# A change to a kernel

A Trainium2 kernel in raw Bass. Each change is traced through the code before it is run; then its result is given, and at the end why.

## The inputs

The reference program's inputs, by name, type and shape:

~~~text
x: float32 [6250, 256]
src: int32 [100000]
dst: int32 [100000]
edge_weight: float32 [100000]
L0_gnn_centers: float32 [64]
L0_gnn_widths: float32 [64]
L0_gnn_rbf_w1: float32 [64, 64]
L0_gnn_rbf_b1: float32 [64]
L0_gnn_rbf_w2: float32 [64, 64]
L0_gnn_rbf_b2: float32 [64]
L0_gnn_filt_w1: float32 [64, 256]
L0_gnn_filt_b1: float32 [256]
L0_gnn_filt_w2: float32 [256, 256]
L0_gnn_filt_b2: float32 [256]
L0_gnn_filt_w3: float32 [256, 256]
L0_gnn_filt_b3: float32 [256]
L0_gnn_node_w: float32 [256, 256]
L0_gnn_node_b: float32 [256]
L0_gnn_ln_g: float32 [256]
L0_gnn_ln_b: float32 [256]
L0_gnn_gate_w: float32 [256, 256]
L0_gnn_gate_b: float32 [256]
~~~

## The kernel

This version passes the check below. Parts that the changes do not touch are left out, as marked.

~~~python
from contextlib import ExitStack
import numpy as np
import concourse.bass as bass
from concourse import mybir
P = 128
HID = 256
R = 64
N_NODES = 6250
N_EDGES = 100000
G_T = 5
G_ROWS = G_T * P
N_GROUPS = 10
N_PAD = N_GROUPS * G_ROWS
DUMP = N_PAD
T_ROWS = N_PAD + P
TILE = P
CHUNK = 4 * TILE
SUPER = 2 * CHUNK
N_SUPER = -(-N_EDGES // SUPER)
N_SUPER += N_SUPER % 2
N_CHUNK = 2 * N_SUPER
E_PAD = N_SUPER * SUPER
E_COLS = E_PAD // P
N_TAB = 2
CUTOFF = 10.0
EPS_W = 1e-05
EPS_LN = 1e-05
ROUND = 1.5 * 2.0 ** 23
# ... lines 29 to 32 left out
ALU = mybir.AluOpType
ACT = mybir.ActivationFunctionType
AX_X = mybir.AxisListType.X
def build(nc, x, src_cols, src_rows, dst_cols, dist, centers, widths, w1, b1, w2t, b2, f1, fb1,
          f2, fb2, f3, fb3, node_w, node_b, ln_g, ln_b, gate_w, gate_b, out):
    with ExitStack() as ctx:
        def sb(name, shape, dt=F32):
            return ctx.enter_context(nc.sbuf_tensor(name, shape, dt))
        def ps(name):
            return ctx.enter_context(nc.psum_tensor(name, [P, 512], F32))
        def sem(name):
            return ctx.enter_context(nc.semaphore(name))
        hn_tab = nc.dram_tensor("hn_tab", [N_PAD, HID], F32).ap()
        agg = [nc.dram_tensor(f"agg{i}", [T_ROWS, HID], F32).ap() for i in range(N_TAB)]
        env_d = nc.dram_tensor("env_d", [E_PAD], F32).ap()
        w1_sb = sb("w1_sb", [P, P])
        w2t_sb = sb("w2t_sb", [R, P])
        f1_sb = sb("f1_sb", [R, HID])
        w23_sb = sb("w23_sb", [P, HID])
        w23_p = [sb(f"w23_p{i}", [P, HID], F32R) for i in range(2)]
        f2_p = [sb(f"f2_p{i}", [P, 2, HID], F32R) for i in range(2)]
        f3_p = [sb(f"f3_p{i}", [P, 2, HID], F32R) for i in range(2)]
        f2_sb = sb("f2_sb", [P, 2, HID])
        f3_sb = sb("f3_sb", [P, 2, HID])
        nw_sb = sb("nw_sb", [P, 2, HID])
        gw_sb = sb("gw_sb", [P, 2, HID])
        b1_sb = sb("b1_sb", [P, 1])
        b2_sb = sb("b2_sb", [R, 1])
        fb1_sb = sb("fb1_sb", [P, 2])
        b23_sb = sb("b23_sb", [P, 2])
        fb2_sb = sb("fb2_sb", [P, 2])
        same_lo = sb("same_lo", [P, 8, P])
        b3_rows = same_lo[0:96, 0:6, :].rearrange("p (k a) e -> p k (a e)", k=3)
        b3_bf = sb("b3_bf", [96, 3, HID], BF16)
        b3_parts = sb("b3_parts", [96, HID], BF16)
# ... lines 68 to 75 left out
        ident = sb("ident", [P, P])
        lower = sb("lower", [P, P])
        dump_i = sb("dump_i", [P, 1], I32)
        dump_f = sb("dump_f", [P, 1])
# ... lines 80 to 82 left out
        ev = [stage[:, (i + 1) * E_COLS:(i + 2) * E_COLS] for i in range(3)]
        a1 = stage[:, 0:CHUNK]
        a2 = [stage[:, (1 + m) * CHUNK:(2 + m) * CHUNK] for m in range(2)]
        a3 = [stage[:, (3 + m) * CHUNK:(4 + m) * CHUNK] for m in range(2)]
        xg = [sb(f"xg{i}", [P, G_T, HID]) for i in range(2)]
        hg = [sb(f"hg{i}", [P, G_T, HID]) for i in range(2)]
# ... lines 89 to 91 left out
        st2 = [sb(f"st2{i}", [P, G_T, 2]) for i in range(2)]
        var_e = sb("var_e", [P, G_T])
        seed = sb("seed", [P, G_T], I32)
        yy = sb("yy", [P, G_T])
        rstd = [sb(f"rstd{i}", [P, G_T]) for i in range(4)]
        rows = sb("rows", [P, 16, 2 * HID])
        hn_g = [[rows[:, 4 * i + j, :] for j in range(4)] for i in range(2)]
        summed = [[rows[:, 8 + 4 * i + j, :] for j in range(4)] for i in range(2)]
        rows_flat = rows[:].rearrange("p a n -> p (a n)")
        tab = [[rows_flat[:, (N_TAB * i + k) * G_T * HID:(N_TAB * i + k + 1) * G_T * HID].rearrange("p (t h) -> p t h", t=G_T)
                for k in range(N_TAB)] for i in range(2)]
        d_bc = [sb(f"d_bc{i}", [P, CHUNK]) for i in range(2)]
        e_bc = [sb(f"e_bc{i}", [P, CHUNK]) for i in range(2)]
        src_r = [sb(f"src_r{i}", [P, SUPER], I32) for i in range(2)]
        src_c = [sb(f"src_c{i}", [P, 8], I32) for i in range(2)]
        dst_c = [sb(f"dst_c{i}", [P, 8], I32) for i in range(2)]
        u = [sb(f"u{i}", [P, CHUNK]) for i in range(2)]
        usq = [sb(f"usq{i}", [P, CHUNK]) for i in range(2)]
        rbf = [sb(f"rbf{i}", [P, CHUNK]) for i in range(2)]
        r_in = [sb(f"r_in{i}", [P, CHUNK]) for i in range(2)]
        a1_p = [[sb(f"a1_p{i}{j}", [P, CHUNK], F32R) for j in range(2)] for i in range(2)]
        same = [sb(f"same{i}", [P, 8, P]) for i in range(2)]
        n_before = sb("n_before", [P, 8])
        is_dup = sb("is_dup", [P, 8])
        to_dump = sb("to_dump", [P, 8])
        src_f = sb("src_f", [P, 8])
        target = [sb(f"target{i}", [P, 8], I32) for i in range(2)]
        a2_p = [[sb(f"a2_p{i}{j}", [P, 2, CHUNK], F32R) for j in range(2)] for i in range(2)]
        a3_p = [[sb(f"a3_p{i}{j}", [P, 2, CHUNK], F32R) for j in range(2)] for i in range(2)]
        msg = [[sb(f"msg{i}_{j}", [P, 2, HID]) for j in range(2)] for i in range(2)]
        z1 = ps("z1")
        z2 = [ps("z2a"), ps("z2b")]
        z3 = [ps("z3a"), ps("z3b")]
        wps = [ps("wa"), ps("wb")]
        cps = ps("cps")
        w1_clear = sem("w1_clear")
        wts_in = sem("wts_in")
        bc_in = sem("bc_in")
        dist_in = sem("dist_in")
        p_step = sem("p_step")
        pool_pass = sem("pool_pass")
        ve_pass = sem("ve_pass")
        p_const = sem("p_const")
        x_in = [sem("x_in0"), sem("x_in1")]
# ... lines 136 to 166 left out
        u_ready = sem("u_ready")
        sq_ready = sem("sq_ready")
        exp_ready = sem("exp_ready")
        r_ready = sem("r_ready")
        z1_ready = sem("z1_ready")
        a1_ready = sem("a1_ready")
        z2_ready = sem("z2_ready")
        a2_ready = sem("a2_ready")
        z3_ready = sem("z3_ready")
        a3_ready = sem("a3_ready")
        lo1_ready = sem("lo1_ready")
        lo2_ready = sem("lo2_ready")
        lo3_ready = sem("lo3_ready")
        part_ready = sem("part_ready")
        w_ready = sem("w_ready")
        msg_ready = sem("msg_ready")
        same_ready = sem("same_ready")
        lo_ready = sem("lo_ready")
        cnt_ready = sem("cnt_ready")
        dup_ready = sem("dup_ready")
        dump_ready = sem("dump_ready")
        tgt_ready = sem("tgt_ready")
        c_ready = sem("c_ready")
        sum_ready = sem("sum_ready")
        N_WTS = 17
        N_BC = 4
        LN_STEPS = 14
# ... lines 194 to 196 left out
        agg_v = [a[0:N_PAD, :].rearrange("(g p t) h -> g p t h", p=P, t=G_T) for a in agg]
        dist_ch = dist.rearrange("(c a e) -> c a e", a=1, e=CHUNK)
        env_ch = env_d.rearrange("(c a e) -> c a e", a=1, e=CHUNK)
        srow_v = src_rows.rearrange("(s a e) -> s a e", a=1, e=SUPER)
        def row(v, n=P):
            return v.rearrange("(a n) -> a n", a=1).to_broadcast([n, v.shape[0]])
        def col(v):
            return v.rearrange("(n a) -> n a", a=1)
        def per_tile(v, n=G_T):
            return v[:].rearrange("p (a h) -> p a h", a=1).to_broadcast([P, n, HID])
        def count(engine, semaphore, n):
            if not isinstance(n, int) or n > 0:
                engine.wait_ge(semaphore, n)
        def node_loop(eng, step, extra):
            for g in range(2):
                step(g, g // 2, g % 2)
            with eng.Fori(1, N_GROUPS // 2) as it:
                for half in range(2):
                    step(it * 2 + half, it, half)
            for g in range(N_GROUPS, N_GROUPS + extra):
                step(g, g // 2, g % 2)
        def edge_loop(eng, step, extra):
            for t in range(8):
                step(t, t // 4, t % 4)
            with eng.Fori(2, N_CHUNK // 4 - 1) as it:
                for k in range(4):
                    step(it * 4 + k, it, k)
            for t in range(N_CHUNK - 4, N_CHUNK + extra):
                step(t, t // 4, t % 4)
        TERMS = ((0, 0), (0, 1), (1, 0))
        def exists(c, last=N_CHUNK):
            return not isinstance(c, int) or 0 <= c < last
        block = ctx.enter_context(nc.Block())
        @block.sync
        def _(sp):
            sp.dma_start(dist_c, dist.rearrange("(p c) -> p c", p=P)).then_inc(dist_in, 16)
            def weights():
                for dst, src in ((nb_bc[:], node_b), (lg_bc[:], ln_g), (lb_bc[:], ln_b), (gb_bc[:], gate_b)):
                    sp.dma_start(dst, row(src)).then_inc(bc_in, 16)
                sp.wait_ge(w1_clear, 1)
                for dst, src in ((w1_sb[0:R, 0:R], w1), (w1_sb[R:P, R:P], w1),
                                 (w2t_sb[:], w2t), (f1_sb[:], f1),
                                 (f2_sb[:], f2.rearrange("(k p) n -> p k n", p=P)),
                                 (f3_sb[:], f3.rearrange("(k p) n -> p k n", p=P)),
                                 (nw_sb[:], node_w.rearrange("(k p) n -> p k n", p=P)),
                                 (gw_sb[:], gate_w.rearrange("(k p) n -> p k n", p=P)),
                                 (b1_sb[0:R, :], col(b1)), (b1_sb[R:P, :], col(b1)),
                                 (b2_sb[:], col(b2)),
                                 (fb1_sb[:], fb1), (fb2_sb[:], fb2),
                                 (b3_rows[:, 0, :], row(fb3, 96)),
                                 (cen_sb[0:R, :], col(centers)), (cen_sb[R:P, :], col(centers)),
                                 (wid_sb[:], widths)):
                    sp.dma_start(dst, src).then_inc(wts_in, 16)
            def nodes(g, n, half):
                if exists(g, N_GROUPS):
                    count(sp, h_ready, g - 1)
                    sp.dma_start(xg[half][:], x_v[g]).then_inc(x_in[half], 16)
                if isinstance(g, int) and g == 0:
                    weights()
                if exists(g - 1, N_GROUPS):
                    sp.wait_ge(h_ready, g)
                    sp.dma_start(agg_v[0][g - 1], hg[1 - half][:]).then_inc(h_out[1 - half], 16)
                if exists(g - 2, N_GROUPS):
                    sp.wait_ge(hn_ready, g - 1)
                    sp.dma_start(hn_v[g - 2], og[half][:]).then_inc(hn_out[half], 16)
# ... lines 262 to 265 left out
            def distances(s, q):
                count(sp, r_ready, s - 1)
                for half in range(2):
                    part = slice(half * R, half * R + R)
                    sp.dma_start(d_bc[q][part, :], dist_ch[s * 2 + half].to_broadcast([R, CHUNK])).then_inc(d_in[q], 16)
                    sp.dma_start(e_bc[q][part, :], env_ch[s * 2 + half].to_broadcast([R, CHUNK])).then_inc(d_in[q], 16)
            def indices(s, q):
                count(sp, tgt_ready, s - 1)
                count(sp, msg_ready, s * 4 - 4)
                sp.dma_start(src_r[q][:], srow_v[s].to_broadcast([P, SUPER])).then_inc(idx_in[q], 16)
                sp.dma_start(src_c[q][:], src_cols[s]).then_inc(idx_in[q], 16)
                sp.dma_start(dst_c[q][:], dst_cols[s]).then_inc(idx_in[q], 16)
            def two(n):
                for q in range(2):
                    distances(n * 2 + q, q)
                if not isinstance(n, int) or n > 0:
                    indices(n * 2 - 1, 1)
                indices(n * 2, 0)
# ... lines 284 to 288 left out
            for i in range(N_TAB):
                sp.wait_ge(scat[i], 16 * N_SUPER * 8 // N_TAB)
            def last(g, n, half):
                if exists(g, N_GROUPS):
                    count(sp, out_ready, g - 1)
                    for i in range(N_TAB):
                        sp.dma_start(tab[half][i], agg_v[i][g]).then_inc(tab_in[half], 16)
                    sp.dma_start(xg[half][:], x_v[g]).then_inc(tab_in[half], 16)
                if exists(g - 1, N_GROUPS):
                    sp.wait_ge(out_ready, g)
                    sp.dma_start(out_v[g - 1], og[1 - half][:]).then_inc(out_st[1 - half], 16)
# ... lines 300 to 303 left out
        def _(pool):
            pool.memset(w1_sb[:], 0.0).then_inc(w1_clear, 1)
            pool.memset(ident[:], 0.0).then_inc(p_step, 1)
            pool.memset(lower[:], 1.0).then_inc(p_step, 1)
            pool.iota(dump_i[:], pattern=[[0, 1]], base=DUMP, channel_multiplier=1).then_inc(p_step, 1)
            for i in range(N_TAB):
# ... lines 310 to 326 left out
            def gather(s, n, q, j):
                pool.indirect_dma_start(
                    out=hn_g[q][j // 2][:, (j % 2) * HID:(j % 2 + 1) * HID], out_offset=None, in_=hn_tab,
                    in_offset=bass.IndirectOffsetOnAxis(ap=dst_c[q][:, j:j + 1], axis=0),
                ).then_inc(gath[q][j // 2], 16)
            def scatter(s, n, q, j):
                i = j % N_TAB
                per = 8 // N_TAB
                if j % 2 == 0:
                    pool.wait_ge(sum_ready, s * 4 + j // 2 + 1)
                if j == 0:
                    pool.wait_ge(tgt_ready, s + 1)
# ... lines 339 to 345 left out
            def superchunk(s, n, q):
                if exists(s, N_SUPER):
                    pool.wait_ge(idx_in[q], 48 * (n + 1))
                if isinstance(s, int) and s == 2:
                    for half in range(2):
                        pool.wait_ge(h_out[half], 16 * N_GROUPS // 2)
                for j in range(8):
                    if exists(s, N_SUPER):
                        if j % 2 == 0:
                            count(pool, msg_ready, s * 4 - 8 + j // 2 + 1)
                            if not isinstance(s, int):
                                pool.sem_inc(pool_pass, 1)
                        gather(s, n, q, j)
                    if exists(s - 2, N_SUPER):
                        scatter(s - 2, n - 1, q, j)
            for s in range(4):
                superchunk(s, s // 2, s % 2)
            with pool.Fori(2, N_SUPER // 2) as it:
                for q in range(2):
                    superchunk(it * 2 + q, it, q)
            for s in range(N_SUPER, N_SUPER + 2):
                superchunk(s, s // 2, s % 2)
        @block.scalar
        def _(act):
            def transposed(g, half, ready, prev_used, done):
                act.wait_ge(ready, g + 1)
                count(act, prev_used, g - 1)
                flat = hT[half][:].rearrange("p t k n -> p (t k n)")
                for b, bank in enumerate((z1, z2[0], z2[1])):
                    n = min(512, G_T * HID - 512 * b)
                    i = act.activation(flat[:, 512 * b:512 * b + n], bank[:, 0:n], ACT.Copy)
                i.then_inc(done, 1)
            act.wait_ge(v_small, 1)
            act.wait_ge(v_env, 4)
            act.activation(ev[1], ev[0], ACT.Sin, bias=half_pi[:], scale=-2.0 * np.pi).then_inc(a_env, 1)
            node_loop(act, lambda g, n, half: transposed(g, half, t_ready, np_ready, hT_ready), 0)
            def squares(s, q):
                act.wait_ge(u_ready, s + 1)
                act.activation(usq[q][:], u[q][:], ACT.Square).then_inc(sq_ready, 1)
            def exps(s, q):
                act.wait_ge(sq_ready, s + 1)
                count(act, r_ready, s - 1)
                act.activation(rbf[q][:], usq[q][:], ACT.Exp, scale=-0.5).then_inc(exp_ready, 1)
            def silu1(s, q):
                act.wait_ge(z1_ready, s + 1)
                count(act, z2_ready, s * 4 - 4)
                count(act, lo1_ready, s)
                act.activation(a1, z1[:], ACT.Silu, bias=b1_sb[:])
                act.activation(a1_p[q][0][:], z1[:], ACT.Silu, bias=b1_sb[:]).then_inc(a1_ready, 1)
            def step(t, n, k):
                if exists(t):
                    for m in range(2):
                        act.wait_ge(z2_ready, t * 2 + m + 1)
                        if m == 0:
                            count(act, z3_ready, t * 2 - 2)
                        count(act, lo2_ready, t * 2 - 1 + m)
                        act.activation(a2[m], z2[m][:], ACT.Silu, bias=b23_sb[:, m:m + 1])
                        act.activation(a2_p[k % 2][0][:, m, :], z2[m][:], ACT.Silu, bias=b23_sb[:, m:m + 1]).then_inc(a2_ready, 1)
                if k % 2 == 1:
                    s = n * 2 + (k + 1) // 2
                    if exists(s, N_SUPER):
                        silu1(s, (k + 1) // 2 % 2)
                c = t - 3
                q = ((k + 1) // 2) % 2
                def take_sums(pair):
                    if exists(c):
                        act.wait_ge(c_ready, c * 2 + pair + 1)
                        h = (k + 1) % 2
                        slot = 2 * h + pair
                        for i in range(N_TAB):
                            count(act, scat[i], (c * 2 + pair - 7) * (32 // N_TAB))
                        act.activation(summed[q][slot], cps[:], ACT.Copy).then_inc(sum_ready, 1)
                if exists(t - 1):
                    for m in range(2):
                        act.wait_ge(z3_ready, (t - 1) * 2 + m + 1)
                        if m == 0:
                            count(act, w_ready, t * 2 - 4)
                        count(act, lo3_ready, t * 2 - 3 + m)
                        act.activation(a3[m], z3[m][:], ACT.Silu, bias=fb2_sb[:, m:m + 1])
                        act.activation(a3_p[(k + 1) % 2][0][:, m, :], z3[m][:], ACT.Silu, bias=fb2_sb[:, m:m + 1]).then_inc(a3_ready, 1)
                for pair in range(2):
                    take_sums(pair)
                if k == 1 and exists(n * 2 + 2, N_SUPER):
                    for i in range(2):
                        squares(n * 2 + 2 + i, i)
                    for i in range(2):
                        exps(n * 2 + 2 + i, i)
            for q in range(2):
                squares(q, q)
            for q in range(2):
                exps(q, q)
            silu1(0, 0)
            edge_loop(act, step, 3)
            def last(g, n, half):
                if exists(g, N_GROUPS):
                    transposed(g, half, ft_ready, gp_ready, fnT_ready)
                    act.wait_ge(gz_ready, g + 1)
                    act.activation(tab[half][0], og[half][:], ACT.Sigmoid).then_inc(sg_ready, 1)
            node_loop(act, last, 0)
        @block.tensor
        def _(pe):
            pe.wait_ge(wts_in, 16 * N_WTS)
            nc.tensor.matmul(z3[0][:, 0:HID], w2t_sb[:], f1_sb[:], start=True, stop=True)
            for m in range(2):
                i = nc.tensor.matmul(z3[1][:, m:m + 1], f1_sb[:, m * P:(m + 1) * P], b2_sb[:], start=True, stop=True)
            i.then_inc(fuse_mm, 1)
            pe.wait_ge(p_const, 2)
            pe.wait_ge(fuse_v, 2)
            def group(g, src, half, ready, tr, trT, prod, prod_used, w):
                pe.wait_ge(ready, g + 1)
                count(pe, trT, g)
                for x_ in range(2 * G_T):
                    bank = (z1, z2[0], z2[1])[x_ // 4]
                    i = nc.tensor.transpose(bank[:, (x_ % 4) * P:(x_ % 4 + 1) * P],
                                            src[half][:, x_ // 2, (x_ % 2) * P:(x_ % 2 + 1) * P], ident[:])
                i.then_inc(tr, 1)
                pe.wait_ge(trT, g + 1)
                count(pe, prod_used, g)
                for t in range(G_T):
                    bank = (z3[0], z3[1], wps[0])[t // 2]
                    for kk in range(2):
                        i = nc.tensor.matmul(bank[:, (t % 2) * HID:(t % 2 + 1) * HID], hT[half][:, t, kk, :], w[:, kk, :],
                                             start=kk == 0, stop=kk == 1)
                i.then_inc(prod, 1)
            node_loop(pe, lambda g, n, half: group(g, hg, half, h_ready, t_ready, hT_ready, np_ready, hn_ready, nw_sb), 0)
            def layer1(s, q):
                pe.wait_ge(r_ready, s + 1)
                if isinstance(s, int) and s == 0:
                    pe.wait_ge(hT_ready, N_GROUPS)
                count(pe, a1_ready, s)
                nc.tensor.matmul(z1[:], w1_sb[:], r_in[q][:], start=True, stop=True).then_inc(z1_ready, 1)
            def step(t, n, k):
                if exists(t):
                    h = k % 2
                    part = slice(h * R, h * R + R)
                    q = k // 2
                    if h == 0:
                        pe.wait_ge(a1_ready, n * 2 + q + 1)
                        pe.wait_ge(lo1_ready, n * 2 + q + 1)
                    for m in range(2):
                        count(pe, a2_ready, t * 2 - 1 + m)
                        for x_, (wi, ai) in enumerate(TERMS):
                            i = nc.tensor.matmul(z2[m][:], w23_p[wi][part, m * P:(m + 1) * P], a1_p[q][ai][part, :],
                                                 start=x_ == 0, stop=x_ == 2)
                        i.then_inc(z2_ready, 1)
                if k % 2 == 1:
                    s = n * 2 + (k + 1) // 2
                    if exists(s, N_SUPER):
                        layer1(s, (k + 1) // 2 % 2)
                c = t - 3
                q3 = ((k + 1) // 2) % 2
                h3 = (k + 1) % 2
                def add_equal(pair):
                    if not exists(c):
                        return
                    pe.wait_ge(msg_ready, c * 2 + pair + 1)
                    if pair == 0 and h3 == 0:
                        pe.wait_ge(same_ready, n * 2 + (k + 1) // 2 - 1)
                    count(pe, sum_ready, c * 2 + pair)
                    for i2 in range(2):
                        i = nc.tensor.matmul(cps[:, i2 * HID:(i2 + 1) * HID], same[q3][:, h3 * 4 + pair * 2 + i2, :],
                                             msg[h3][pair][:, i2, :], start=True, stop=True)
                    i.then_inc(c_ready, 1)
                if exists(t - 1):
                    c1 = (k + 1) % 2
                    pe.wait_ge(a2_ready, t * 2)
                    pe.wait_ge(lo2_ready, t * 2)
                    for m in range(2):
                        count(pe, a3_ready, t * 2 - 3 + m)
                        for kk in range(2):
                            for x_, (wi, ai) in enumerate(TERMS):
                                i = nc.tensor.matmul(z3[m][:], f2_p[wi][:, kk, m * P:(m + 1) * P], a2_p[c1][ai][:, kk, :],
                                                     start=kk + x_ == 0, stop=kk + x_ == 3)
                        i.then_inc(z3_ready, 1)
                c2 = k % 2
                for pair in range(2):
                    add_equal(pair)
                    if exists(t - 2):
                        if pair == 0:
                            pe.wait_ge(a3_ready, t * 2 - 2)
                            pe.wait_ge(lo3_ready, t * 2 - 2)
                        count(pe, msg_ready, t * 2 - 5 + pair)
                        for i2 in range(2):
                            tile = pair * 2 + i2
                            o = wps[pair][:, i2 * HID:(i2 + 1) * HID]
                            nc.tensor.matmul(o, ones_bf[:], b3_parts[:], start=True, stop=False)
                            for kk in range(2):
                                for x_, (ai, wi) in enumerate(TERMS):
                                    i = nc.tensor.matmul(o, a3_p[c2][ai][:, kk, tile * P:(tile + 1) * P], f3_p[wi][:, kk, :],
                                                         start=False, stop=kk + x_ == 3)
                        i.then_inc(w_ready, 1)
            layer1(0, 0)
            pe.wait_ge(hn_ready, N_GROUPS)
            pe.wait_ge(part_ready, 6)
            edge_loop(pe, step, 3)
            pe.wait_ge(sum_ready, 2 * N_CHUNK)
            node_loop(pe, lambda g, n, half: group(g, hg, half, fn_ready, ft_ready, fnT_ready, gp_ready, gz_ready, gw_sb), 0)
        @block.vector
        def _(ve):
            V = nc.vector
# ... lines 546 to 548 left out
            ve.wait_ge(dist_in, 16)
            V.tensor_scalar(ev[0], dist_c, 0.5 / CUTOFF, ROUND, ALU.mult, ALU.add).then_inc(v_env, 1)
            ve.wait_ge(v_env, 1)
            V.tensor_scalar(ev[1], ev[0], -ROUND, None, ALU.add).then_inc(v_env, 1)
            ve.wait_ge(v_env, 2)
            V.scalar_tensor_tensor(ev[2], dist_c, 0.5 / CUTOFF, ev[1], ALU.mult, ALU.subtract).then_inc(v_env, 1)
            ve.wait_ge(v_env, 3)
            V.scalar_tensor_tensor(ev[0], ev[2], -1.0, ev[2], ALU.mult, ALU.max).then_inc(v_env, 1)
            ve.wait_ge(v_env, 4)
            V.tensor_scalar(ev[2], dist_c, CUTOFF, 0.5, ALU.is_lt, ALU.mult).then_inc(v_env, 1)
            ve.wait_ge(a_env, 1)
            ve.wait_ge(v_env, 5)
            V.scalar_tensor_tensor(ev[0], ev[1], 1.0, ev[2], ALU.add, ALU.mult).then_inc(env_ok, 1)
            def layernorm(g, half, src, dst, wait, base):
                for t in range(G_T):
# ... lines 564 to 574 left out
                ve.wait_ge(ln_step, base + 4)
                V.tensor_scalar(rstd[0][:].bitcast(I32), seed[:], -1.0, float(0x5F3759DF), ALU.mult, ALU.add).then_inc(ln_step, 1)
                for k in range(3):
                    ve.wait_ge(ln_step, base + 5 + 3 * k)
                    V.scalar_tensor_tensor(yy[:], rstd[k][:], -0.5, rstd[k][:], ALU.mult, ALU.mult).then_inc(ln_step, 1)
                    ve.wait_ge(ln_step, base + 6 + 3 * k)
                    V.tensor_tensor(yy[:], yy[:], var_e[:], ALU.mult).then_inc(ln_step, 1)
                    ve.wait_ge(ln_step, base + 7 + 3 * k)
                    V.scalar_tensor_tensor(rstd[k + 1][:], yy[:], 1.5, rstd[k][:], ALU.add, ALU.mult).then_inc(ln_step, 1)
                ve.wait_ge(ln_step, base + LN_STEPS)
                for t in range(G_T):
                    i = V.tensor_scalar(dst[:, t, :], src[:, t, :], st2[half][:, t, 0:1], rstd[3][:, t:t + 1], ALU.subtract, ALU.mult)
                return i
            def nodes(g, n, half):
# ... lines 589 to 595 left out
                if exists(g - 1, N_GROUPS):
# ... lines 597 to 600 left out
                    count(ve, hn_out[1 - half], (n - 1 + half) * 16)
                    for b, bank in enumerate((z3[0], z3[1], wps[0])):
                        w = min(2, G_T - 2 * b)
                        i = V.tensor_tensor(o[:, 2 * b:2 * b + w, :], bank[:, 0:w * HID].rearrange("p (a h) -> p a h", h=HID),
                                            per_tile(nb_bc, w), ALU.add)
                    i.then_inc(hn_ready, 1)
            def small_weights():
                ve.wait_ge(wts_in, 16 * N_WTS)
                V.scalar_tensor_tensor(rw_sb[:], wid_sb[:], -1.0, wid_sb[:], ALU.mult, ALU.max).then_inc(v_small, 1)
                ve.wait_ge(v_small, 4)
                V.tensor_scalar(rw_sb[:], rw_sb[:], EPS_W, None, ALU.add).then_inc(v_small, 1)
                ve.wait_ge(v_small, 5)
                V.reciprocal(rw_sb[:], rw_sb[:]).then_inc(v_small, 1)
                V.tensor_copy(b3_bf[:, 0, :], b3_rows[:, 0, :]).then_inc(b3_step, 1)
                for k in range(2):
                    ve.wait_ge(b3_step, 2 * k + 1)
                    V.tensor_tensor(b3_rows[:, k + 1, :], b3_rows[:, k, :], b3_bf[:, k, :], ALU.subtract).then_inc(b3_step, 1)
                    ve.wait_ge(b3_step, 2 * k + 2)
                    V.tensor_copy(b3_bf[:, k + 1, :], b3_rows[:, k + 1, :]).then_inc(b3_step, 1)
                ve.wait_ge(b3_step, 5)
                for k in range(3):
                    V.tensor_copy(b3_parts[32 * k:32 * k + 1, :], b3_bf[32 * k:32 * k + 1, k, :]).then_inc(b3_step, 1)
                ve.wait_ge(fuse_mm, 1)
                V.tensor_copy(w23_sb[:], z3[0][:, 0:HID]).then_inc(fuse_v, 1)
                V.tensor_tensor(b23_sb[:], z3[1][:, 0:2], fb1_sb[:], ALU.add).then_inc(fuse_v, 1)
                ve.wait_ge(p_step, 3)
                V.tensor_copy(dump_f[:], dump_i[:]).then_inc(v_small, 1)
                ve.wait_ge(p_const, 2)
                ve.wait_ge(v_small, 7)
                ve.wait_ge(b3_step, 8)
            def weight_parts():
                ve.wait_ge(fuse_v, 2)
                for x_, (whole, parts) in enumerate(((w23_sb, w23_p), (f2_sb, f2_p), (f3_sb, f3_p))):
                    V.tensor_copy(parts[0][:], whole[:]).then_inc(part_ready, 1)
                    ve.wait_ge(part_ready, 2 * x_ + 1)
                    V.tensor_tensor(parts[1][:], whole[:], parts[0][:].bitcast(F32), ALU.subtract).then_inc(part_ready, 1)
            small_weights()
            node_loop(ve, nodes, 1)
            weight_parts()
            def scaled(s, n, q):
                ve.wait_ge(d_in[q], 64 * (n + 1))
                count(ve, sq_ready, s - 1)
                V.tensor_scalar(u[q][:], d_bc[q][:], cen_sb[:], rw_sb[:], ALU.subtract, ALU.mult).then_inc(u_ready, 1)
            def basis(s, q):
                ve.wait_ge(exp_ready, s + 1)
                count(ve, z1_ready, s - 1)
                V.tensor_tensor(r_in[q][:], rbf[q][:], e_bc[q][:], ALU.mult).then_inc(r_ready, 1)
            def targets(s, n, q):
                ve.wait_ge(idx_in[q], 48 * (n + 1))
                count(ve, c_ready, s * 4 - 4)
                sc = src_c[q][:]
                V.tensor_tensor(same[q][:], src_r[q][:].rearrange("p (j e) -> p j e", j=8),
                                sc.rearrange("p (j a) -> p j a", a=1).to_broadcast([P, 8, P]), ALU.is_equal).then_inc(same_ready, 1)
                V.tensor_scalar(to_dump[:], sc, -1.0, dump_f[:], ALU.mult, ALU.add).then_inc(dump_ready, 1)
                ve.wait_ge(same_ready, s + 1)
                V.tensor_tensor(same_lo[:], same[q][:], lower[:].rearrange("p (a e) -> p a e", a=1).to_broadcast([P, 8, P]),
                                ALU.mult).then_inc(lo_ready, 1)
                ve.wait_ge(lo_ready, s + 1)
                V.tensor_reduce(n_before[:], same_lo[:], AX_X, ALU.add).then_inc(cnt_ready, 1)
                ve.wait_ge(cnt_ready, s + 1)
                ve.wait_ge(dump_ready, s + 1)
                V.scalar_tensor_tensor(is_dup[:], n_before[:], 1.0, to_dump[:], ALU.min, ALU.mult).then_inc(dup_ready, 1)
                ve.wait_ge(dup_ready, s + 1)
                for i in range(N_TAB):
                    count(ve, scat[i], (s - 1) * (16 * 8 // N_TAB))
                V.tensor_tensor(target[q][:], is_dup[:], sc, ALU.add).then_inc(tgt_ready, 1)
            def rest1(s, q):
                ve.wait_ge(a1_ready, s + 1)
                count(ve, z2_ready, s * 4 - 4)
                V.tensor_tensor(a1_p[q][1][:], a1, a1_p[q][0][:].bitcast(F32), ALU.subtract).then_inc(lo1_ready, 1)
            def rest(c, k, ready, a, a_p, read, done):
                for m in range(2):
                    ve.wait_ge(ready, c * 2 + m + 1)
                    if m == 0:
                        count(ve, read, c * 2 - 2)
                    V.tensor_tensor(a_p[k % 2][1][:, m, :], a[m], a_p[k % 2][0][:, m, :].bitcast(F32),
                                    ALU.subtract).then_inc(done, 1)
            def messages(c, n, k):
                s_half = k % 2
                q = (k % 4) // 2
                n2 = n + (k - k % 4) // 4
                for pair in range(2):
                    ve.wait_ge(w_ready, c * 2 + pair + 1)
                    ve.wait_ge(gath[q][s_half * 2 + pair], 32 * (n2 + 1))
                    count(ve, c_ready, c * 2 - 3 + pair)
                    V.tensor_tensor(msg[s_half][pair][:].rearrange("p a h -> p (a h)"), wps[pair][:],
                                    hn_g[q][s_half * 2 + pair], ALU.mult).then_inc(msg_ready, 1)
            def step(t, n, k):
                if k == 1 and exists(n * 2 + 2, N_SUPER):
                    for i in range(2):
                        scaled(n * 2 + 2 + i, n + 1, i)
                if exists(t):
                    rest(t, k, a2_ready, a2, a2_p, z3_ready, lo2_ready)
                if k % 2 == 1 and exists(n * 2 + (k + 1) // 2, N_SUPER):
                    rest1(n * 2 + (k + 1) // 2, (k + 1) // 2 % 2)
                if k == 2 and exists(n * 2 + 2, N_SUPER):
                    for i in range(2):
                        basis(n * 2 + 2 + i, i)
                if exists(t - 1):
                    rest(t - 1, k + 1, a3_ready, a3, a3_p, w_ready, lo3_ready)
                if exists(t - 2):
                    messages(t - 2, n, k - 2)
                if k % 2 == 0:
                    s = n * 2 + k // 2 - 1
                    if exists(s, N_SUPER):
                        targets(s, n - 1 + k // 2, (k // 2 + 1) % 2)
            for s in range(2):
# ... lines 708 to 712 left out
            def gated(g, n, half):
                for b, bank in enumerate((z3[0], z3[1], wps[0])):
                    w = min(2, G_T - 2 * b)
                    if b == 0:
                        ve.wait_ge(gp_ready, g + 1)
                        count(ve, out_st[half], 16 * n)
                    i = V.tensor_tensor(og[half][:, 2 * b:2 * b + w, :], bank[:, 0:w * HID].rearrange("p (a h) -> p a h", h=HID),
                                        per_tile(gb_bc, w), ALU.add)
                i.then_inc(gz_ready, 1)
            def finished(g, n, half):
                ve.wait_ge(sg_ready, g + 1)
                V.tensor_tensor(tab[half][1], hg[half][:], tab[half][0], ALU.mult).then_inc(fg_ready, 1)
                ve.wait_ge(fg_ready, g + 1)
                V.tensor_tensor(og[half][:], tab[half][1], xg[half][:], ALU.add).then_inc(out_ready, 1)
            LN0 = N_GROUPS * (LN_STEPS + 1)
            F_STEPS = LN_STEPS + 3
            def last(g, n, half):
                if exists(g, N_GROUPS):
# ... lines 731 to 736 left out
                    ve.wait_ge(ln_step, base + LN_STEPS + 2)
                    V.tensor_tensor(hg[half][:], hg[half][:], per_tile(lg_bc), ALU.mult).then_inc(ln_step, 1)
                    ve.wait_ge(ln_step, base + LN_STEPS + 3)
                    V.tensor_tensor(hg[half][:], hg[half][:], per_tile(lb_bc), ALU.add).then_inc(fn_ready, 1)
# ... lines 741 to 744 left out
_INS = ["x", "src_cols", "src_rows", "dst_cols", "dist", "centers", "widths", "w1", "b1", "w2t", "b2", "f1", "fb1",
        "f2", "fb2", "f3", "fb3", "node_w", "node_b", "ln_g", "ln_b", "gate_w", "gate_b"]
def kernel(x, src, dst, edge_weight, L0_gnn_centers, L0_gnn_widths, L0_gnn_rbf_w1, L0_gnn_rbf_b1,
# ... lines 748 to 752 left out
    def pad(a, n, value=0):
        a = np.asarray(a)
        return np.concatenate([a, np.full((n - a.shape[0],) + a.shape[1:], value, a.dtype)])
    def columns(a):
        return np.ascontiguousarray(a.reshape(N_SUPER, 8, TILE).transpose(0, 2, 1))
    def halves(a):
        return np.ascontiguousarray(np.asarray(a).reshape(2, P).T)
# ... lines 760 to 773 left out
    args = [nc.dram_tensor(n, arrays[n].shape, mybir.dt.from_np(arrays[n].dtype), kind="ExternalInput").ap() for n in _INS]
    args.append(nc.dram_tensor("out", (N_PAD, HID), F32, kind="ExternalOutput").ap())
# ... lines 776 to 779 left out
~~~

## The check

Each version is built for the chip and then run in the instruction-level simulator with its race detector on. The run must end, and the outputs must be finite and agree with the reference within bounds. A version can fail by a data race, a semaphore race, a deadlock, NaN or inf, wrong values, a read of memory that it has not written, or a refusal by the build. The simulator fills memory that was never written with NaN and refuses most reads of bytes that still belong to an earlier tile. The race detector takes semaphore waits and drains, with what follows from them, as order. Queue order serves between TensorE's matmuls and transposes, except in the row-tile case below; on another engine it does not order a compute instruction's write after an earlier compute instruction's read, whatever the distance. It also counts as data races, when nothing orders them, two engines on one PSUM bank and 32-partition quadrant, reads included; two matmuls from different row tiles of one tiling mode into one bank and quadrant; and two Pool instructions in which different Q7 cores both read or both write the same 16 partitions, the cores being counted from each operand's start partition. A wait on an engine's compute instruction covers its earlier compute instructions. Most reads of SBUF or PSUM bytes last written under another tensor's name are refused, padding included.

## Change 1, to the kernel above

~~~diff
--- before.py
+++ after.py
@@ -52,8 +52,6 @@
         w23_p = [sb(f"w23_p{i}", [P, HID], F32R) for i in range(2)]
         f2_p = [sb(f"f2_p{i}", [P, 2, HID], F32R) for i in range(2)]
         f3_p = [sb(f"f3_p{i}", [P, 2, HID], F32R) for i in range(2)]
-        f2_sb = sb("f2_sb", [P, 2, HID])
-        f3_sb = sb("f3_sb", [P, 2, HID])
         nw_sb = sb("nw_sb", [P, 2, HID])
         gw_sb = sb("gw_sb", [P, 2, HID])
         b1_sb = sb("b1_sb", [P, 1])
@@ -98,6 +96,8 @@
         hn_g = [[rows[:, 4 * i + j, :] for j in range(4)] for i in range(2)]
         summed = [[rows[:, 8 + 4 * i + j, :] for j in range(4)] for i in range(2)]
         rows_flat = rows[:].rearrange("p a n -> p (a n)")
+        f2_sb = rows[:, 14, :].rearrange("p (k n) -> p k n", k=2)
+        f3_sb = rows[:, 15, :].rearrange("p (k n) -> p k n", k=2)
         tab = [[rows_flat[:, (N_TAB * i + k) * G_T * HID:(N_TAB * i + k + 1) * G_T * HID].rearrange("p (t h) -> p t h", t=G_T)
                 for k in range(N_TAB)] for i in range(2)]
         d_bc = [sb(f"d_bc{i}", [P, CHUNK]) for i in range(2)]
@@ -106,11 +106,9 @@
         src_c = [sb(f"src_c{i}", [P, 8], I32) for i in range(2)]
         dst_c = [sb(f"dst_c{i}", [P, 8], I32) for i in range(2)]
         u = [sb(f"u{i}", [P, CHUNK]) for i in range(2)]
-        usq = [sb(f"usq{i}", [P, CHUNK]) for i in range(2)]
-        rbf = [sb(f"rbf{i}", [P, CHUNK]) for i in range(2)]
         r_in = [sb(f"r_in{i}", [P, CHUNK]) for i in range(2)]
         a1_p = [[sb(f"a1_p{i}{j}", [P, CHUNK], F32R) for j in range(2)] for i in range(2)]
-        same = [sb(f"same{i}", [P, 8, P]) for i in range(2)]
+        same = [sb(f"same{i}", [P, 8, P], F32R) for i in range(2)]
         n_before = sb("n_before", [P, 8])
         is_dup = sb("is_dup", [P, 8])
         to_dump = sb("to_dump", [P, 8])
@@ -118,12 +116,13 @@
         target = [sb(f"target{i}", [P, 8], I32) for i in range(2)]
         a2_p = [[sb(f"a2_p{i}{j}", [P, 2, CHUNK], F32R) for j in range(2)] for i in range(2)]
         a3_p = [[sb(f"a3_p{i}{j}", [P, 2, CHUNK], F32R) for j in range(2)] for i in range(2)]
-        msg = [[sb(f"msg{i}_{j}", [P, 2, HID]) for j in range(2)] for i in range(2)]
+        msg = [sb(f"msg{j}", [P, 2 * HID]) for j in range(2)]
+        msg_p = [[[sb(f"msg_p{i}{j}{k}", [P, 2 * HID], F32R) for k in range(2)] for j in range(2)] for i in range(2)]
         z1 = ps("z1")
         z2 = [ps("z2a"), ps("z2b")]
         z3 = [ps("z3a"), ps("z3b")]
         wps = [ps("wa"), ps("wb")]
-        cps = ps("cps")
+        cps = [ps("cps"), z1]
         w1_clear = sem("w1_clear")
         wts_in = sem("wts_in")
         bc_in = sem("bc_in")
@@ -180,6 +179,8 @@
         part_ready = sem("part_ready")
         w_ready = sem("w_ready")
         msg_ready = sem("msg_ready")
+        mhi_ready = sem("mhi_ready")
+        mlo_ready = sem("mlo_ready")
         same_ready = sem("same_ready")
         lo_ready = sem("lo_ready")
         cnt_ready = sem("cnt_ready")
@@ -236,8 +237,8 @@
                 sp.wait_ge(w1_clear, 1)
                 for dst, src in ((w1_sb[0:R, 0:R], w1), (w1_sb[R:P, R:P], w1),
                                  (w2t_sb[:], w2t), (f1_sb[:], f1),
-                                 (f2_sb[:], f2.rearrange("(k p) n -> p k n", p=P)),
-                                 (f3_sb[:], f3.rearrange("(k p) n -> p k n", p=P)),
+                                 (f2_sb, f2.rearrange("(k p) n -> p k n", p=P)),
+                                 (f3_sb, f3.rearrange("(k p) n -> p k n", p=P)),
                                  (nw_sb[:], node_w.rearrange("(k p) n -> p k n", p=P)),
                                  (gw_sb[:], gate_w.rearrange("(k p) n -> p k n", p=P)),
                                  (b1_sb[0:R, :], col(b1)), (b1_sb[R:P, :], col(b1)),
@@ -381,11 +382,10 @@
             node_loop(act, lambda g, n, half: transposed(g, half, t_ready, np_ready, hT_ready), 0)
             def squares(s, q):
                 act.wait_ge(u_ready, s + 1)
-                act.activation(usq[q][:], u[q][:], ACT.Square).then_inc(sq_ready, 1)
+                act.activation(u[q][:], u[q][:], ACT.Square).then_inc(sq_ready, 1)
             def exps(s, q):
                 act.wait_ge(sq_ready, s + 1)
-                count(act, r_ready, s - 1)
-                act.activation(rbf[q][:], usq[q][:], ACT.Exp, scale=-0.5).then_inc(exp_ready, 1)
+                act.activation(u[q][:], u[q][:], ACT.Exp, scale=-0.5).then_inc(exp_ready, 1)
             def silu1(s, q):
                 act.wait_ge(z1_ready, s + 1)
                 count(act, z2_ready, s * 4 - 4)
@@ -405,6 +405,9 @@
                     s = n * 2 + (k + 1) // 2
                     if exists(s, N_SUPER):
                         silu1(s, (k + 1) // 2 % 2)
+                if k == 1 and exists(n * 2 + 2, N_SUPER):
+                    for i in range(2):
+                        squares(n * 2 + 2 + i, i)
                 c = t - 3
                 q = ((k + 1) // 2) % 2
                 def take_sums(pair):
@@ -414,7 +417,7 @@
                         slot = 2 * h + pair
                         for i in range(N_TAB):
                             count(act, scat[i], (c * 2 + pair - 7) * (32 // N_TAB))
-                        act.activation(summed[q][slot], cps[:], ACT.Copy).then_inc(sum_ready, 1)
+                        act.activation(summed[q][slot], cps[pair][:], ACT.Copy).then_inc(sum_ready, 1)
                 if exists(t - 1):
                     for m in range(2):
                         act.wait_ge(z3_ready, (t - 1) * 2 + m + 1)
@@ -423,13 +426,11 @@
                         count(act, lo3_ready, t * 2 - 3 + m)
                         act.activation(a3[m], z3[m][:], ACT.Silu, bias=fb2_sb[:, m:m + 1])
                         act.activation(a3_p[(k + 1) % 2][0][:, m, :], z3[m][:], ACT.Silu, bias=fb2_sb[:, m:m + 1]).then_inc(a3_ready, 1)
+                if k == 1 and exists(n * 2 + 2, N_SUPER):
+                    for i in range(2):
+                        exps(n * 2 + 2 + i, i)
                 for pair in range(2):
                     take_sums(pair)
-                if k == 1 and exists(n * 2 + 2, N_SUPER):
-                    for i in range(2):
-                        squares(n * 2 + 2 + i, i)
-                    for i in range(2):
-                        exps(n * 2 + 2 + i, i)
             for q in range(2):
                 squares(q, q)
             for q in range(2):
@@ -472,7 +473,7 @@
                 pe.wait_ge(r_ready, s + 1)
                 if isinstance(s, int) and s == 0:
                     pe.wait_ge(hT_ready, N_GROUPS)
-                count(pe, a1_ready, s)
+                count(pe, sum_ready, s * 4 - 8)
                 nc.tensor.matmul(z1[:], w1_sb[:], r_in[q][:], start=True, stop=True).then_inc(z1_ready, 1)
             def step(t, n, k):
                 if exists(t):
@@ -498,13 +499,17 @@
                 def add_equal(pair):
                     if not exists(c):
                         return
-                    pe.wait_ge(msg_ready, c * 2 + pair + 1)
+                    pe.wait_ge(mlo_ready, c * 2 + pair + 1)
                     if pair == 0 and h3 == 0:
                         pe.wait_ge(same_ready, n * 2 + (k + 1) // 2 - 1)
-                    count(pe, sum_ready, c * 2 + pair)
+                    count(pe, sum_ready, c * 2 - 1 + pair)
+                    if pair == 1 and k % 2 == 1:
+                        pe.wait_ge(a1_ready, n * 2 + (k + 1) // 2 + 1)
                     for i2 in range(2):
-                        i = nc.tensor.matmul(cps[:, i2 * HID:(i2 + 1) * HID], same[q3][:, h3 * 4 + pair * 2 + i2, :],
-                                             msg[h3][pair][:, i2, :], start=True, stop=True)
+                        part = slice(i2 * HID, (i2 + 1) * HID)
+                        for x_ in range(2):
+                            i = nc.tensor.matmul(cps[pair][:, part], same[q3][:, h3 * 4 + pair * 2 + i2, :],
+                                                 msg_p[h3][pair][x_][:, part], start=x_ == 0, stop=x_ == 1)
                     i.then_inc(c_ready, 1)
                 if exists(t - 1):
                     c1 = (k + 1) % 2
@@ -630,21 +635,21 @@
                 ve.wait_ge(b3_step, 8)
             def weight_parts():
                 ve.wait_ge(fuse_v, 2)
-                for x_, (whole, parts) in enumerate(((w23_sb, w23_p), (f2_sb, f2_p), (f3_sb, f3_p))):
-                    V.tensor_copy(parts[0][:], whole[:]).then_inc(part_ready, 1)
+                for x_, (whole, parts) in enumerate(((w23_sb[:], w23_p), (f2_sb, f2_p), (f3_sb, f3_p))):
+                    V.tensor_copy(parts[0][:], whole).then_inc(part_ready, 1)
                     ve.wait_ge(part_ready, 2 * x_ + 1)
-                    V.tensor_tensor(parts[1][:], whole[:], parts[0][:].bitcast(F32), ALU.subtract).then_inc(part_ready, 1)
+                    V.tensor_tensor(parts[1][:], whole, parts[0][:].bitcast(F32), ALU.subtract).then_inc(part_ready, 1)
             small_weights()
             node_loop(ve, nodes, 1)
             weight_parts()
             def scaled(s, n, q):
                 ve.wait_ge(d_in[q], 64 * (n + 1))
-                count(ve, sq_ready, s - 1)
+                count(ve, r_ready, s - 1)
                 V.tensor_scalar(u[q][:], d_bc[q][:], cen_sb[:], rw_sb[:], ALU.subtract, ALU.mult).then_inc(u_ready, 1)
             def basis(s, q):
                 ve.wait_ge(exp_ready, s + 1)
                 count(ve, z1_ready, s - 1)
-                V.tensor_tensor(r_in[q][:], rbf[q][:], e_bc[q][:], ALU.mult).then_inc(r_ready, 1)
+                V.tensor_tensor(r_in[q][:], u[q][:], e_bc[q][:], ALU.mult).then_inc(r_ready, 1)
             def targets(s, n, q):
                 ve.wait_ge(idx_in[q], 48 * (n + 1))
                 count(ve, c_ready, s * 4 - 4)
@@ -653,7 +658,7 @@
                                 sc.rearrange("p (j a) -> p j a", a=1).to_broadcast([P, 8, P]), ALU.is_equal).then_inc(same_ready, 1)
                 V.tensor_scalar(to_dump[:], sc, -1.0, dump_f[:], ALU.mult, ALU.add).then_inc(dump_ready, 1)
                 ve.wait_ge(same_ready, s + 1)
-                V.tensor_tensor(same_lo[:], same[q][:], lower[:].rearrange("p (a e) -> p a e", a=1).to_broadcast([P, 8, P]),
+                V.tensor_tensor(same_lo[:], same[q][:].bitcast(F32), lower[:].rearrange("p (a e) -> p a e", a=1).to_broadcast([P, 8, P]),
                                 ALU.mult).then_inc(lo_ready, 1)
                 ve.wait_ge(lo_ready, s + 1)
                 V.tensor_reduce(n_before[:], same_lo[:], AX_X, ALU.add).then_inc(cnt_ready, 1)
@@ -683,8 +688,12 @@
                     ve.wait_ge(w_ready, c * 2 + pair + 1)
                     ve.wait_ge(gath[q][s_half * 2 + pair], 32 * (n2 + 1))
                     count(ve, c_ready, c * 2 - 3 + pair)
-                    V.tensor_tensor(msg[s_half][pair][:].rearrange("p a h -> p (a h)"), wps[pair][:],
-                                    hn_g[q][s_half * 2 + pair], ALU.mult).then_inc(msg_ready, 1)
+                    V.tensor_tensor(msg[pair][:], wps[pair][:], hn_g[q][s_half * 2 + pair], ALU.mult).then_inc(msg_ready, 1)
+                    hi, lo = msg_p[s_half][pair]
+                    ve.wait_ge(msg_ready, c * 2 + pair + 1)
+                    V.tensor_copy(hi[:], msg[pair][:]).then_inc(mhi_ready, 1)
+                    ve.wait_ge(mhi_ready, c * 2 + pair + 1)
+                    V.tensor_tensor(lo[:], msg[pair][:], hi[:].bitcast(F32), ALU.subtract).then_inc(mlo_ready, 1)
             def step(t, n, k):
                 if k == 1 and exists(n * 2 + 2, N_SUPER):
                     for i in range(2):
~~~

### Trace

1. The diff, hunk by hunk.
- `f2_sb`, `f3_sb` lose their own buffers and become views of `rows[:, 14, :]` and `rows[:, 15, :]`, which are also `summed[1][2]` and `summed[1][3]`.
- `usq`, `rbf` go. `same` becomes F32R.
- `msg` becomes two buffers, and eight F32R `msg_p` buffers appear. `cps` becomes `[cps, z1]`.
- New semaphores `mhi_ready`, `mlo_ready`.
- The weight DMAs use the views.
- `squares` and `exps` work in place on `u`. The `r_ready` wait leaves `exps`. At k == 1 both move earlier in ScalarE's step.
- `take_sums` reads `cps[pair]`.
- `layer1` swaps its `a1_ready` wait for `sum_ready, s * 4 - 8`.
- `add_equal` waits on `mlo_ready`, on `sum_ready` at `c * 2 - 1 + pair`, and on odd k with pair 1 on `a1_ready`. It issues two matmuls per half.
- `weight_parts`, `scaled`, `basis`, `targets` and `messages` follow.

2. Space per partition. Removed: `f2_sb`+`f3_sb` 2 x 2048, `usq`+`rbf` 4 x 2048, old `msg` 4 x 2048, in all 20480 bytes. Added: `msg` 2 x 2048 and `msg_p` 8 x 2048, in all 20480. Growth is zero. PSUM stays at eight banks, since `z1` is reused.

3. Do the weights in `rows` survive until they are split? The DMAs write slots 14 and 15 and count in `wts_in`, and VectorE waits `16 * N_WTS` in `small_weights`. `weight_parts` reads them. `summed[1][2]` is first written by `take_sums`, after a `c_ready`. TensorE issues no `add_equal` before `pe.wait_ge(part_ready, 6)`, so those writes come after the reads. Gathers touch slots 0 to 7 only. The overlap is ordered on the printed lines.

4. `u` in place. `scaled(s)` writes `u[q]`, last read by `basis(s-2)`, whose count is s-1: `count(ve, r_ready, s - 1)` matches. `squares` waits `u_ready`, `exps` waits `sq_ready, s + 1`, `basis` waits `exp_ready, s + 1`. Each in-place stage has a completion wait in front of it. At k == 1 VectorE issues `scaled` first in its step, so the earlier `squares` on ScalarE can be fed.

5. `msg[pair]` is now single. The product for c overwrites bytes read by the subtract of c-1. Queue order on VectorE would not serve. For pair 0, the wait `msg_ready` for (c-1, pair 1) came after that subtract, and it covers earlier VectorE instructions. For pair 1, the wait `msg_ready` of (c, pair 0) does so. `msg_p[s_half][pair]` was last read by TensorE for c-2, count (c-2)*2+pair+1 = 2c-3+pair, exactly the `c_ready` wait that stands before the product. The copy and the subtract come behind it.

6. `cps[pair]` reuse. The last reader is `take_sums` for (c-1, pair), number 2(c-1)+pair+1 = 2c-1+pair, and the wait has that number.

7. `z1` shared between `layer1` and `add_equal(1)`. At odd t, s = (t+1)/2, and the preceding pair-1 write was for c = t-4, whose sum is number 2(t-4)+2 = 2t-6. `s * 4 - 8` = 2t-6, so it agrees. Does dropping `a1_ready, s` expose `silu1(s-1)`? Step t-1 has h == 0 and waits `a1_ready` at (t-1)/2+1 = s. That covers it, t=1 included (step 0 waits for 1).

8. The other direction: `add_equal(1)` overwrites `z1` after `layer1(s)`. At t=3 (n=0, k=3), c=0: wait 0*2+2+1 = 3, and `silu1(2)` in ScalarE's step 3 makes the third increment, before its `take_sums`. At t=4 the silu of s=2 was already awaited at t=3. Middle trip, it=10, k=1, t=41: s=21, wait 22, supplied by `silu1(21)` in the same step. `silu1(21)` needs `z1_ready` 22 (issued just before by TensorE), `z2_ready` 80 and `lo1_ready` 21, all from earlier work or from instructions that precede the wait. No cycle in steady state.

9. Last trips. N_SUPER = ceil(100000/1024) = 98, already even; N_CHUNK = 196. The `Fori` runs it = 2..47, t = 8..191. Python steps then run t = 192..198.
- t=193: n=48, k=1, s=97, `exists(97, 98)` true. TensorE issues `layer1(97)`, ScalarE `silu1(97)`. Wait is 96+1+1 = 98.
- t=195: n=48, k=3, s=98, `exists(98, 98)` false. Neither `layer1` nor `silu1` is issued. But `add_equal(1)` has c=192, which exists, and its guard is only `if pair == 1 and k % 2 == 1:`. It waits `a1_ready` >= 96+2+1 = 99.

10. Can `a1_ready` reach 99? Its one increment is in `silu1`: `silu1(0, 0)` before the loop, then s = 1..97 from the steps. That is 98 in total. The ScalarE block is printed in full, and `a1_ready` belongs to the silu there. The final `node_loop` on ScalarE increments `fnT_ready` and others, not this one. The wait at t=195 is never met. At t=197 (n=49, k=1) the same line would ask for 100.

11. What follows from the stall: TensorE never issues pair 1 of c=192, so `c_ready` stops at 385. ScalarE's `take_sums(1)` at step 195 waits for 386, `sum_ready` stops, the last scatters do not go out, and sync waits on `scat`. All engines stop.

12. Could something fail earlier? `same` in F32R is written by VectorE's is_equal and read by `same_lo` through `.bitcast(F32)`. `msg_p` tiles are rounded by VectorE writes, and both matmul operands are F32R, as in the other split products. The two matmuls per half are start/stop pairs in sequence, each half closed before the other begins in the bank, so no `first_mm` clears an open partial sum (the Trainium skill's PSUM page warns of that). A [P, 512] fp32 read or write fits one bank. Row tiling by `part` goes to the `z2` banks, not to `z1`. Nothing here is refused or raced.

13. Weighing: the in-place `u`, the shared `rows`, single `msg` and shared `z1` are all covered. One fault is certain on every schedule: the unguarded wait for `a1_ready` 99 at t=195, where only 98 increments exist. `scatter` is partly left out, which does not bear on it. The forecast is a hang in the tail of the edge loop.

Verdict before the run: it deadlocks (chance of passing: 3 in 100).

### Result

The version deadlocked.

~~~text
DeadlockException: Deadlock detected!
simulate(): machine quiescent with 40 timeline(s) still parked — deadlock:
  core 0 I-1415: parked on SemWait { wait: SyncWait { sync_type: semaphore, id: 179, ant_name: Some("c_ready"), wait_mode: sem_ge_imm, wait_value: Some(386), wait_reg: None }, receive_overhead_ns: 4 }
  core 0 I-241: parked on SemWait { wait: SyncWait { sync_type: semaphore, id: 153, ant_name: Some("scat0"), wait_mode: sem_ge_imm, wait_value: Some(6272), wait_reg: None }, receive_overhead_ns: 0 }
  core 0 I-2718: parked on SemWait { wait: SyncWait { sync_type: semaphore, id: 160, ant_name: Some("a1_ready"), wait_mode: sem_ge_imm, wait_value: Some(99), wait_reg: None }, receive_overhead_ns: 29 }
~~~

## Trying a fix

Steps 9 to 11 found this fault: I-2718 is TensorE's wait for a1_ready 99, of which 98 exist; I-1415 (c_ready 386) and I-241 (scat0 6272) starve behind it. The wait needs layer1's guard, exists(s, N_SUPER), which also covers t=197.

~~~diff
--- before.py
+++ after.py
@@ -504,5 +504,5 @@
                         pe.wait_ge(same_ready, n * 2 + (k + 1) // 2 - 1)
                     count(pe, sum_ready, c * 2 - 1 + pair)
-                    if pair == 1 and k % 2 == 1:
+                    if pair == 1 and k % 2 == 1 and exists(n * 2 + (k + 1) // 2, N_SUPER):
                         pe.wait_ge(a1_ready, n * 2 + (k + 1) // 2 + 1)
                     for i2 in range(2):
~~~

At t=195 and t=197 the guard sees s=98 and 99 and drops the waits; every earlier one stays, the last asking for 98. With no new layer1, z1 holds nothing unread: silu1(97) was awaited at t=193, and the earlier pair-1 sums by sum_ready. Inside Fori exists is true and s ends at 96. No space or count changes. What remains is a race or rounding fault that the hang hid, which the printed waits make unlikely. Chance of passing: 92 in 100.

The patched version passed the check.

The check now runs to its end, so the hang is gone and no second fault showed behind it. The patch cures the fault: it drops only the waits at t = 195 and t = 197, where no `layer1` is issued, and gives up no part of the change and no overlap. The run tested the whole patched version, not each hunk alone, and it was not run on a chip.

## Why change 1 failed

A wait for a per-item count may stand only where the producer reaches that count. The rule comes from the code's arithmetic: `silu1` is issued under `exists(s, N_SUPER)`, and the same test on the wait keeps it to counts that the producer reaches. Before the change `cps` was a bank of its own, and the `a1_ready` wait for `z1` stood in `layer1`, which already runs under that test.

On a chip. A chip would hang too; the Trainium skill's page on debugging hangs lists unsatisfiable semaphore waits as a cause. Not run there.

The trace in hindsight. The forecast before the first run was right, and by the true cause. Steps 9 and 10 decided it, and step 11's 385 and 386 recount correctly. Step 10's note on t = 197 also holds, and the same added condition removes that wait.

The patched version's pass is consistent with steps 3 to 8 and 12: the views in `rows`, in-place `u`, single `msg` per pair, shared `z1` and F32R operands raised no complaint in the simulator. Step 13 names the left-out part of `scatter`, but the finding does not rest on it.

To carry over. When a change makes one engine wait on another's per-item semaphore inside a loop that runs on past the producer's last item, evaluate the wait in each step after that item and compare it with the producer's total. Every count waited for must be one that the producer reaches; putting the producer's existence condition on the wait is one way to ensure it, where no later use needs the wait.
